# A change to a kernel

A Trainium2 kernel in raw Bass. Each change is traced through the code before it is run; then its result is given, and at the end why.

## The inputs

From the reference program:

~~~python
kernel_name = 'mk_flamingo_gated_d1_seqx_r8_34ac9a'
~~~

The reference program's inputs, by name, type and shape:

~~~text
x: float32 [16, 128, 256]
ctx_2048: float32 [16, 128, 256]
g_xattn: float32 [1]
g_ffn: float32 [1]
L0_xattn_ssm_kernel: float32 [16, 256]
L0_xattn_D: float32 [16]
L0_ffn_w_norm: float32 [256]
L0_ffn_w_router: float32 [256, 32]
L0_ffn_w_gate: float32 [32, 256, 176]
L0_ffn_w_up: float32 [32, 256, 176]
L0_ffn_w_down: float32 [32, 176, 256]
L0_ffn_sw_gate: float32 [256, 704]
L0_ffn_sw_up: float32 [256, 704]
L0_ffn_sw_down: float32 [704, 256]
L0_ffn_w_shared_gate: float32 [256, 1]
~~~

## The kernel

This version passes the check below. Parts that the changes do not touch are left out, as marked.

~~~python
from contextlib import ExitStack
import concourse.bass as bass
from concourse import mybir
F32 = mybir.dt.float32
F32R = mybir.dt.float32r
BF16 = mybir.dt.bfloat16
U32 = mybir.dt.uint32
ALU = mybir.AluOpType
ACT = mybir.ActivationFunctionType
AX = mybir.AxisListType
P = 128
B, S, L = 16, 128, 256
HD = 8
H = S // HD
G, GB = 4, 4
NP_ = H // 2
E, K, F = 32, 4, 176
FC = F // 2
CAP = 128
FS = 704
NF = FS // P
FR = FS - NF * P
NJ = NF + 1
UNITS = NJ + GB
ROW = L + E + 1
NR = E + 1
ACCR = B * S + CAP
KPAD = 384
KVR = 8
HPARTS = 4
NPRE, NW, NX, NO = 5, 16, 8, 8
CLOSE, TAIL = 24, 2
FAR = 1.0e6
LN_EPS, RMS_EPS = 1e-5, 1e-6
UNIT_AT = {(1, 6): 0, (1, 7): 1,
           (2, 0): 2, (2, 1): 3, (2, 2): 4, (2, 3): 5, (2, 4): 6, (2, 5): 7, (2, 6): 8, (2, 7): 9,
           (3, 0): 10, (3, 2): 11, (3, 3): 12, (3, 5): 13, (3, 6): 14, (3, 7): 15}
LATE = 16
UNITS_EXPERT = range(31, 40)
def flamingo_block(nc, x, ctx_in, g_xattn, g_ffn, ssm_kernel, ssm_D, w_norm, w_router, w_gate, w_up,
                   w_down, sw_gate, sw_up, sw_down, w_shared_gate, out):
    scratch_k = nc.dram_tensor("taps", [H, KPAD], F32).ap()
    buf = nc.dram_tensor("dispatched", [E * CAP, ROW], F32).ap()
    accs = [nc.dram_tensor(f"expert_sum{i}", [ACCR, L], F32).ap() for i in range(3)]
    with ExitStack() as stack:
        def sb(name, shape, dt=F32):
            return stack.enter_context(nc.sbuf_tensor(name, shape, dt))
        def ps(name, shape):
            return stack.enter_context(nc.psum_tensor(name, shape, F32))
        def sem(name):
            return stack.enter_context(nc.semaphore(name))
        def f32(ap):
            return ap.bitcast(F32)
        def parts(whole, sizes):
            at, got = 0, []
            for n in sizes:
                got.append(whole[:, at:at + n])
                at += n
            return got
        x_sb = sb("x_sb", [P, B, L])
        WGU, WD = 2 * 2 * F, 2 * L
        WSLOT = WGU + WD
# ... lines 63 to 66 left out
        TT = c[0].rearrange("m (h l) -> m h l", h=H)
# ... lines 68 to 70 left out
        Z = c[4].rearrange("l (a e j i) -> l a e j i", a=2, e=16, j=HD)
# ... lines 72 to 89 left out
        with nc.sbuf_tensor("shared", [P, sum(s_sizes)], F32) as shared:
            pass
        LO, HI = 0, 1
        act = sb("act", [P, NJ, GB * S])
        silu_s = sb("silu", [P, 2, GB * S])
# ... lines 95 to 101 left out
        rows = sb("rows", [P, 2, GB, ROW])
        wsg = sb("wsg", [P, 2])
        wn = sb("wn", [P, 2])
        ident = sb("ident", [P, P])
# ... lines 106 to 110 left out
        tok = sb("tok", [P, B])
# ... lines 112 to 129 left out
        lg = sb("lg", [P, GB, NR])
        mx = sb("mx", [P, GB, 8])
        ix = sb("ix", [P, GB, 8], U32)
        ixf = sb("ixf", [P, GB, 8])
        nmx = sb("nmx", [P, GB])
# ... lines 135 to 139 left out
        M = sb("M", [P, GB, E], BF16)
# ... lines 141 to 147 left out
        Y = ps("Y", [P, 4, 512])
        pg = ps("pg", [P, 512])
        pu = ps("pu", [P, 512])
        pd = ps("pd", [P, 512])
        pm = ps("pm", [P, 512])
        first_banks = [pg, pu, pd, pm]
        def k_bank(g, b):
            return first_banks[b] if g == 0 else pd[:, 0:2 * P]
        def q_bank(g, b):
            return Y[:, b] if g == 0 else pd[:, 2 * P:4 * P]
        def late_bank(t, half):
            return pd if t == G - 1 and half else pm
        def down_out(b):
            return (pg, pu)[b % 2][:, 0:L]
        def gu_out(e):
            return Y[:, e % 2, 0:2 * F]
        def xt_out(e):
            return Y[:, 2, 0:2 * CAP]
        def at_out(e):
            return pm[0:FC, 0:2 * CAP]
        def y_out(e):
            return (pd[:], Y[:, 3])[e % 2][:, 0:L]
        names = """ker_in k_zero taps_ready taps_out gate_in wr_in wn_in wr_ready sw_in swd_in w_high w_low
            buf_init acc_init z_ready ident_ready consts out_done tanh_done
            stats_ready rq_ready nbq_ready q_ready k_tr q_tr k_evac q_evac kv_ready conv_done y_used o_ready
            oT_done x1_half x1_ready powed nb_ready coef_ready xn_ready base_ready xn_tr xnT_f xnT_high xnT_low
            lg_done topk_ready ix_done exp_done m_ready rank_done rank_used dst_ready rows_ready
            gate_done up_done silu_done act_ready down_done down_used dve pool
            e_tr e_xT e_gu e_silu e_act e_atr e_aT e_y e_yout fin_add""".split()
        s = {n: sem(n) for n in names}
        x_sem = [sem(f"x_in{g}") for g in range(G)]
        ctx_sem = [sem(f"ctx_in{i}") for i in range(GB)]
        disp_sem = [sem(f"dispatched{t}") for t in range(G)]
        hankel_sem = [sem(f"hankel_in{i}") for i in range(HPARTS)]
        gu_sem = [sem(f"gate_up_weights_in{i}") for i in range(NW)]
        wd_sem = [sem(f"down_weights_in{i}") for i in range(NW)]
# ... lines 184 to 186 left out
        def sum_of(e):
            if e < CLOSE:
                return e % 3
            return e % 2 if e < E - TAIL else 0
        def adds_before(e):
            return 16 * sum(sum_of(i) == sum_of(e) for i in range(e))
        def all_added(a):
            return 16 * sum(sum_of(e) == a for e in range(E))
        def load_x(eng, g):
            eng.dma_start(x_sb[:, GB * g:GB * g + GB, :],
                          x[GB * g:GB * g + GB].rearrange("b s l -> s b l")).then_inc(x_sem[g], 16)
        def load_ctx(eng, t):
            eng.dma_start(ctx_st[:, t % GB, :], ctx_in[t]).then_inc(ctx_sem[t % GB], 16)
        block = stack.enter_context(nc.Block())
        @block.sync
        def _(sp):
# ... lines 203 to 213 left out
            def more_ctx(g):
                for t in range(GB * g, GB * g + GB):
                    sp.wait_ge(s["k_tr"], t - GB + 1)
                    load_ctx(sp, t)
            more_ctx(1)
# ... lines 219 to 236 left out
            def weights(e):
                w = e % NW
                for j, src in enumerate((w_gate, w_up)):
                    sp.dma_start(wgu[w][:, j], src[e].rearrange("(p c) f -> p c f", c=2)).then_inc(gu_sem[w], 16)
                sp.dma_start(wd[w], w_down[e].rearrange("(p c) f -> p c f", c=2)).then_inc(wd_sem[w], 16)
# ... lines 242 to 252 left out
            def load_xe(e):
                sp.dma_start(xe[:, e % NX, :], buf[e * CAP:(e + 1) * CAP, :]).then_inc(xe_sem[e % NX], 16)
# ... lines 255 to 258 left out
            PACE = [e + 3 * e // 4 for e in range(E - NW)]
# ... lines 260 to 267 left out
            def load_sum(a):
                sp.wait_ge(add_sem[a], all_added(a))
                for i in range(2 * G):
                    sp.dma_start(sums[a][:, i], accs[a][i * 2 * P:(i + 1) * 2 * P, :].rearrange("(b p) l -> p b l", p=P)
                                 ).then_inc(fin_sem[a][i], 16)
# ... lines 273 to 276 left out
            for i in range(2 * G):
                sp.wait_ge(s["fin_add"], i + 1)
                sp.dma_start(out[2 * i:2 * i + 2].rearrange("b s l -> s b l"), x_sb[:, 2 * i:2 * i + 2, :]).then_inc(s["out_done"], 16)
            sp.wait_ge(s["out_done"], 16 * 2 * G)
        @block.gpsimd
        def _(pool):
            n = [0]
            def link(ins):
                n[0] += 1
                ins.then_inc(s["pool"], 1)
                pool.wait_ge(s["pool"], n[0])
# ... lines 288 to 296 left out
            pool.tensor_copy(zrow[:, ROW - 1:ROW], ide[:, 0:1]).then_inc(s["z_ready"], 1)
            def query_pow(g):
                pool.wait_ge(s["stats_ready"], g + 1)
                pool.tensor_tensor(rq[:], vq[:], neg_half[:, 0:GB], ALU.pow).then_inc(s["rq_ready"], 1)
            def products(g, p):
                pool.wait_ge(s["k_evac"], GB * (g + 1))
                if g:
                    pool.wait_ge(s["conv_done"], NP_ * (g - 1) + p + 1)
                k = kT[:, g % 2, p]
                o = kv[:, p % KVR].rearrange("m e (a r t) -> m e a r t", a=3, r=4)
                for blk, (lo, hi) in enumerate(((0, 0), (0, 4), (4, 4))):
                    i0 = k[:, :, lo:lo + 4].rearrange("m e (r t) -> m e r t", t=1).broadcast_to([P, 16, 4, 4])
                    i1 = k[:, :, hi:hi + 4].rearrange("m e (t r) -> m e t r", t=1).broadcast_to([P, 16, 4, 4])
                    ins = pool.tensor_tensor(o[:, :, blk], i0, i1, ALU.mult)
                ins.then_inc(s["kv_ready"], 1)
            def send(t, i):
                if i == 0:
                    pool.wait_ge(s["buf_init"], 16)
                    pool.wait_ge(s["dst_ready"], t + 1)
                    pool.wait_ge(s["rows_ready"], t + 1)
                    pool.wait_ge(s["xn_ready"], t + 1)
                for j in range(2 * i, 2 * i + 2):
                    pool.indirect_dma_start(buf, bass.IndirectOffsetOnAxis(ap=dsu[:, t % 2, j:j + 1], axis=0),
                                            rows[:, t % 2, j // K, :], None, bounds_check=last_slot, oob_is_err=False
                                            ).then_inc(disp_sem[t], 16)
            def token_pow(t):
                pool.wait_ge(s["x1_ready"], t + 1)
                pool.tensor_tensor(rs[:].rearrange("p a b -> p (a b)"), vs[:].rearrange("p a b -> p (a b)"), neg_half[:],
                                   ALU.pow).then_inc(s["powed"], 1)
            def xn_low(t, c):
                pool.wait_ge(s["xnT_high"], 2 * t + c + 1)
                pool.tensor_tensor(xnT[LO][:, t % 2, c], xnT_f[:, c], f32(xnT[HI][:, t % 2, c]), ALU.subtract
                                   ).then_inc(s["xnT_low"], 1)
            query_pow(0)
            products(0, 0)
            products(0, 1)
            link(pool.memset(ones[:], 1.0))
            link(pool.affine_select(out=tri[:], in_=ones[:], compare_op=ALU.is_gt, fill=0.0, base=0,
                                    pattern=[[1, P]], channel_multiplier=-1))
            query_pow(1)
            products(0, 2)
            link(pool.iota(iota_e[:], pattern=[[1, E]], base=0, channel_multiplier=0, allow_small_or_imprecise_dtypes=True))
            link(pool.iota(slot0[:], pattern=[[CAP, E]], base=0, channel_multiplier=0, allow_small_or_imprecise_dtypes=True))
            link(pool.iota(limit[:], pattern=[[CAP, E]], base=CAP, channel_multiplier=0, allow_small_or_imprecise_dtypes=True))
            link(pool.iota(tok[:], pattern=[[S, B]], base=0, channel_multiplier=1, allow_small_or_imprecise_dtypes=True))
            link(pool.tensor_copy(carry[:], slot0[:]))
            pool.sem_inc(s["consts"], 1)
            for p in range(3, NP_):
                products(0, p)
            for c in range(2):
                pool.wait_ge(s["w_high"], c + 1)
                pool.tensor_tensor(swgu[LO][:, c], swgu_raw[:, c], f32(swgu[HI][:, c]), ALU.subtract).then_inc(s["w_low"], 1)
            query_pow(2)
            for p in range(4):
                products(1, p)
            for g in range(1, G):
                t = g - 1
                for p in range(NP_):
                    if g >= 2 and p < 7:
                        send(t - 1, p + 1)
                    if p < 4:
                        products(g, p + 4)
                    elif g + 1 < G:
                        products(g + 1, p - 4)
                    if p == 1:
                        token_pow(t)
                    if p == 3 and g + 2 < G:
                        query_pow(g + 2)
                    if p in (4, 5):
                        xn_low(t, p - 4)
                    if p == 7:
                        send(t, 0)
            for i in range(1, 5):
                send(G - 2, i)
            token_pow(G - 1)
            for i in range(5, 8):
                send(G - 2, i)
            for c in range(2):
                xn_low(G - 1, c)
            for i in range(8):
                send(G - 1, i)
            pool.wait_ge(s["acc_init"], 48)
            for e in range(E):
                a = sum_of(e)
                pool.wait_ge(s["e_yout"], e + 1)
                if adds_before(e):
                    pool.wait_ge(add_sem[a], adds_before(e))
                pool.indirect_dma_start(accs[a], bass.IndirectOffsetOnAxis(ap=ide[:, e % NO:e % NO + 1], axis=0),
                                        ye[:, e % NO, :], None, compute_op=ALU.add, bounds_check=last_row
                                        ).then_inc(add_sem[a], 16)
        @block.scalar
        def _(act_e):
            load_x(act_e, 0)
            for b in range(GB):
                load_ctx(act_e, b)
            def k_evac(g, b):
                act_e.wait_ge(s["k_tr"] if g == 0 else s["q_tr"], GB * g + b + 1)
                if g >= 2:
                    act_e.wait_ge(s["kv_ready"], NP_ * (g - 1))
                act_e.activation(kT[:, g % 2].rearrange("m p (c b h) i -> m c p b (h i)", c=2, b=GB)[:, :, :, b],
                                 k_bank(g, b)[:, 0:2 * P].rearrange("m (c p r) -> m c p r", c=2, p=NP_), ACT.Copy
                                 ).then_inc(s["k_evac"], 1)
            def q_evac(g, b):
                act_e.wait_ge(s["q_tr"], GB * g + b + 1)
                if g >= 2:
                    act_e.wait_ge(s["y_used"], NP_ * (g - 1))
                act_e.activation(qT[:, g % 2].rearrange("m p (h c b) i -> m c (p h) b i", c=2, b=GB)[:, :, :, b],
                                 q_bank(g, b)[:, 0:2 * P].rearrange("m (c h i) -> m c h i", c=2, i=HD), ACT.Copy
                                 ).then_inc(s["q_evac"], 1)
            def query(g, b):
                act_e.wait_ge(s["nbq_ready"], g)
                act_e.wait_ge(s["q_tr"], GB * (g - 1) + b + 1)
                act_e.activation(q_st[:, b].rearrange("p (c l) -> p c l", c=2)[:, :, ::-1],
                                 x_sb[:, GB * g + b].rearrange("p (c l) -> p c l", c=2), ACT.Identity,
                                 bias=nbq[:, g % 2, b:b + 1], scale=rqs[:, g % 2, b:b + 1]).then_inc(s["q_ready"], 1)
            def silu(n):
                gs, j = n // UNITS, n % UNITS
                if j >= NJ:
                    return
                k = NJ * gs + j
                act_e.wait_ge(s["gate_done"], k + 1)
                if k >= 2:
                    act_e.wait_ge(s["act_ready"], k - 1)
                if j < NF:
                    ins = act_e.activation(silu_s[:, k % 2], pg[:], ACT.Silu)
                else:
                    ins = act_e.activation(silu_s[P - FR:P, k % 2], pg[0:FR, :], ACT.Silu)
                ins.then_inc(s["silu_done"], 1)
            def token_rows(t):
                act_e.wait_ge(s["nb_ready"], t + 1)
                if t >= 2:
                    act_e.wait_ge(disp_sem[t - 2], 16 * GB * K)
                for b in range(GB):
                    ins = act_e.activation(rows[:, t % 2, b, 0:L], x_sb[:, GB * t + b], ACT.Identity,
                                           bias=nb1[:, b:b + 1], scale=rs[:, 1, b:b + 1])
                ins.then_inc(s["xn_ready"], 1)
            def xn_evac(t, c):
                act_e.wait_ge(s["xn_tr"], 2 * t + c + 1)
                if t:
                    act_e.wait_ge(s["lg_done"], t)
                    act_e.wait_ge(s["xnT_low"], 2 * t)
                act_e.activation(xnT_f[:, c], late_bank(t, c)[:], ACT.Copy, scale=wn[:, c:c + 1]).then_inc(s["xnT_f"], 1)
            def xn_high(t, c):
                act_e.wait_ge(s["xnT_f"], 2 * t + c + 1)
                if t >= 2:
                    act_e.wait_ge(s["gate_done"], NJ * (t - 1))
                act_e.activation(xnT[HI][:, t % 2, c], xnT_f[:, c], ACT.Copy).then_inc(s["xnT_high"], 1)
            def exps(t):
                act_e.wait_ge(s["topk_ready"], t + 1)
                for b in range(GB):
                    act_e.activation(ex[:, b, :], lg[:, b, 0:E], ACT.Exp, bias=nmx[:, b:b + 1], accum_out=esum[:, b:b + 1])
                act_e.activation(ez[:], lg[:, :, E], ACT.Exp, scale=-1.0).then_inc(s["exp_done"], 1)
            def base_rows(t):
                act_e.wait_ge(s["coef_ready"], t + 1)
                act_e.wait_ge(s["xn_ready"], t + 1)
                for b in range(GB):
                    xb = x_sb[:, GB * t + b]
                    ins = act_e.activation(xb, xb, ACT.Identity, bias=bb[:, b:b + 1], scale=ba[:, b:b + 1])
                ins.then_inc(s["base_ready"], 1)
            for b in range(GB):
                k_evac(0, b)
            for b in range(GB):
                q_evac(0, b)
            act_e.wait_ge(s["gate_in"], 32)
            act_e.activation(tg[:], gates[:], ACT.Tanh).then_inc(s["tanh_done"], 1)
            act_e.wait_ge(s["wr_in"], 32)
            act_e.activation(wr[:, :, E], wsg[:], ACT.Copy).then_inc(s["wr_ready"], 1)
            act_e.wait_ge(s["wn_in"], 16)
            for b in range(GB):
                query(1, b)
            for b in range(GB):
                k_evac(1, b)
                q_evac(1, b)
            act_e.wait_ge(s["sw_in"], 64)
            for c in range(2):
                act_e.activation(swgu[HI][:, c], swgu_raw[:, c], ACT.Copy).then_inc(s["w_high"], 1)
            query(2, 0)
            for g in range(1, G):
                t = g - 1
                for p in range(NP_):
                    if p < 4 and g + 1 < G:
                        k_evac(g + 1, p)
                        q_evac(g + 1, p)
                        if p < 3:
                            query(g + 1, p + 1)
                    if p == 7 and g + 2 < G:
                        query(g + 2, 0)
                    if p == 2:
                        token_rows(t)
                    if p == 3:
                        xn_evac(t, 0)
                    if (g, p) in UNIT_AT:
                        silu(UNIT_AT[g, p])
                    if p == 3:
                        xn_evac(t, 1)
                        for c in range(2):
                            xn_high(t, c)
                    if p == 4:
                        exps(t)
                    if p == 5:
                        base_rows(t)
            t = G - 1
            token_rows(t)
            xn_evac(t, 0)
            xn_evac(t, 1)
            exps(t)
            silu(LATE + 4)
            for c in range(2):
                xn_high(t, c)
            base_rows(t)
            for n in range(LATE + 5, UNITS_EXPERT[0]):
                silu(n)
            def e_xT(e):
                act_e.wait_ge(s["e_tr"], e + 1)
                if e >= 2:
                    act_e.wait_ge(s["e_gu"], e - 1)
                for c in range(2):
                    ins = act_e.activation(xeT[:, e % 2, c, :], xt_out(e)[:, c * P:(c + 1) * P], ACT.Copy, scale=wn[:, c:c + 1])
                ins.then_inc(s["e_xT"], 1)
            def e_silu(e):
                act_e.wait_ge(s["e_gu"], e + 1)
                if e >= 2:
                    act_e.wait_ge(s["e_act"], e - 1)
                act_e.activation(sge[:, e % 2, :], gu_out(e)[:, 0:F], ACT.Silu).then_inc(s["e_silu"], 1)
            e_xT(0)
            e_xT(1)
            for e in range(E):
                e_silu(e)
                if e + 2 < E:
                    e_xT(e + 2)
                if 1 <= e <= len(UNITS_EXPERT):
                    silu(UNITS_EXPERT[e - 1])
        @block.vector
        def _(dve):
            n = [0]
            def mark(ins):
                n[0] += 1
                ins.then_inc(s["dve"], 1)
                return n[0]
            def after(k):
                dve.wait_ge(s["dve"], k)
            def link(ins):
                after(mark(ins))
            def x_tile(g, b):
                return x_sb[:, GB * g + b]
# ... lines 542 to 545 left out
            def q_stats(g):
                dve.wait_ge(x_sem[g], 16)
                for b in range(GB):
                    ins = dve.bn_stats(st6[:, b, :], x_tile(g, b))
                link(ins)
                for b in range(GB):
                    ins = dve.bn_aggr(mvq[:, b, :], st6[:, b, :])
                link(ins)
                if g:
                    dve.wait_ge(s["rq_ready"], g)
                dve.tensor_scalar(vq[:], mvq[:, :, 1], LN_EPS, None, ALU.add).then_inc(s["stats_ready"], 1)
            def q_coef(g):
                dve.wait_ge(s["rq_ready"], g + 1)
                if g >= 3:
                    dve.wait_ge(s["q_ready"], GB * (g - 1))
                dve.tensor_copy(rqs[:, g % 2], rq[:])
                dve.scalar_tensor_tensor(out=nbq[:, g % 2], in0=mvq[:, :, 0], scalar=-1.0, in1=rq[:], op0=ALU.mult, op1=ALU.mult
                                         ).then_inc(s["nbq_ready"], 1)
            q_stats(0)
            dve.wait_ge(s["rq_ready"], 1)
            for b in range(GB):
                dve.tensor_scalar(q_st[:, b].rearrange("p (c l) -> p c l", c=2)[:, :, ::-1],
                                  x_tile(0, b).rearrange("p (c l) -> p c l", c=2), mvq[:, b, 0:1], rq[:, b:b + 1],
                                  ALU.subtract, ALU.mult).then_inc(s["q_ready"], 1)
            q_stats(1)
            def mult(g, p):
                k = NP_ * g + p
                dve.wait_ge(s["conv_done"], k + 1)
                if p == 0:
                    dve.wait_ge(s["q_evac"], GB * (g + 1))
                if k >= 2:
                    dve.wait_ge(s["o_ready"], k - 1)
                y = Y[:, 2 * (p % 2):2 * (p % 2) + 2, :].rearrange("l a (e n) -> l (a e) n", n=64)[:, :, 0:48]
                y = y.rearrange("l e (a r t) -> l e a r t", a=3, r=4)
                q = qT[:, g % 2, p]
                qs = [q[:, :, 4 * i:4 * i + 4].rearrange("l e (t r) -> l e t r", t=1) for i in range(2)]
                z = Z[:, p % 2]
                dve.tensor_tensor(z[:, :, 0:4, 0:4], y[:, :, 0], qs[0].broadcast_to([P, 16, 4, 4]), ALU.mult)
                dve.tensor_tensor(z[:, :, 4:8, 0:4], y[:, :, 1].rearrange("l e r t -> l e t r"),
                                  qs[0].broadcast_to([P, 16, 4, 4]), ALU.mult)
                dve.tensor_tensor(z[:, :, :, 4:8], y[:, :, 1:3].rearrange("l e a r t -> l e (a r) t"),
                                  qs[1].broadcast_to([P, 16, 8, 4]), ALU.mult).then_inc(s["y_used"], 1)
            def reduce(g, p):
                k = NP_ * g + p
                dve.wait_ge(s["y_used"], k + 1)
                if g >= 2:
                    dve.wait_ge(s["oT_done"], 2 * (g - 1))
                dve.tensor_reduce(oT[:, g % 2, :, 2 * HD * p:2 * HD * (p + 1)].rearrange("l e (a j) -> l a e j", a=2),
                                  Z[:, p % 2].rearrange("l (a e) j t -> l a e j t", a=2), AX.X, ALU.add).then_inc(s["o_ready"], 1)
            def use(n):
                gs, j = n // UNITS, n % UNITS
                k = NJ * gs + j
                if j < NJ:
                    dve.wait_ge(s["silu_done"], k + 1)
                    if j < NF:
                        dve.wait_ge(s["up_done"], NF * gs + j + 1)
                        ins = dve.tensor_tensor(act[:, j, :], silu_s[:, k % 2], pu[:], ALU.mult)
                    else:
                        ins = dve.tensor_tensor(act[0:FR, j, :], silu_s[P - FR:P, k % 2], pg[P - FR:P, :], ALU.mult)
                    ins.then_inc(s["act_ready"], 1)
                else:
                    b = j - NJ
                    dve.wait_ge(s["down_done"], GB * gs + b + 1)
                    dve.wait_ge(s["base_ready"], gs + 1)
                    dve.scalar_tensor_tensor(out=x_tile(gs, b), in0=down_out(b), scalar=sgf[:, gs, b:b + 1], in1=x_tile(gs, b),
                                             op0=ALU.mult, op1=ALU.add).then_inc(s["down_used"], 1)
            x1_mark, sgf_mark = {}, {}
            def x1(t, half):
                dve.wait_ge(s["oT_done"], 2 * t + half + 1)
                if t == 0 and half == 0:
                    dve.wait_ge(s["tanh_done"], 1)
                o = late_bank(t, half)[:].rearrange("p (b c l) -> p b c l", b=2, c=2)
                for i in range(2):
                    xt = x_tile(t, 2 * half + i).rearrange("p (c l) -> p c l", c=2)
                    ins = dve.scalar_tensor_tensor(out=xt, in0=o[:, i, :, ::-1], scalar=tg[:, 0:1], in1=xt,
                                                   op0=ALU.mult, op1=ALU.add)
                ins.then_inc(s["x1_half"], 1)
            def token_stats(t):
                dve.wait_ge(s["x1_half"], 2 * t + 2)
                for b in range(GB):
                    ins = dve.bn_stats(sx6[:, b, :], x_tile(t, b))
                x1_mark[t] = mark(ins)
            def token_vars(t):
                after(x1_mark[t])
                if t:
                    dve.wait_ge(s["coef_ready"], t)
                for b in range(GB):
                    ins = dve.bn_aggr(mv[:, b, :], sx6[:, b, :])
                link(ins)
                if t:
                    dve.wait_ge(s["powed"], t)
                dve.tensor_scalar(vs[:, 1], mv[:, :, 1], 1.0 + RMS_EPS, RMS_EPS * LN_EPS, ALU.mult, ALU.add)
                dve.tensor_scalar(vs[:, 0], mv[:, :, 1], LN_EPS, None, ALU.add).then_inc(s["x1_ready"], 1)
            def token_shift(t):
                dve.wait_ge(s["powed"], t + 1)
                if t:
                    dve.wait_ge(s["xn_ready"], t)
                dve.scalar_tensor_tensor(out=nb1[:], in0=mv[:, :, 0], scalar=-1.0, in1=rs[:, 1], op0=ALU.mult, op1=ALU.mult
                                         ).then_inc(s["nb_ready"], 1)
            def token_coef(t):
                if t:
                    dve.wait_ge(s["base_ready"], t)
                link(dve.tensor_scalar(ba[:], rs[:, 0], tg[:, 1:2], None, ALU.mult))
                link(dve.scalar_tensor_tensor(out=bb[:], in0=mv[:, :, 0], scalar=-1.0, in1=ba[:], op0=ALU.mult, op1=ALU.mult))
                dve.tensor_scalar(ba[:], ba[:], 1.0, None, ALU.add).then_inc(s["coef_ready"], 1)
            def top(t):
                dve.wait_ge(s["lg_done"], t + 1)
                if t:
                    dve.wait_ge(s["exp_done"], t)
                link(dve.tensor_copy(lg[:], pm[:, 0:GB * NR].rearrange("p (b n) -> p b n", b=GB)))
                for b in range(GB):
                    ins = dve.max(mx[:, b, :], lg[:, b, 0:E])
                link(ins)
                dve.tensor_scalar(nmx[:], mx[:, :, 0], -1.0, None, ALU.mult).then_inc(s["topk_ready"], 1)
            def top_index(t):
                for b in range(GB):
                    ins = dve.max_index(ix[:, b, :], mx[:, b, :], lg[:, b, 0:E])
                ins.then_inc(s["ix_done"], 1)
                dve.wait_ge(s["ix_done"], t + 1)
                link(dve.tensor_copy(ixf[:], ix[:]))
                link(dve.tensor_tensor(oh[:], iota_e[:].rearrange("p (a b e) -> p a b e", a=1, b=1).broadcast_to([P, GB, K, E]),
                                       ixf[:, :, 0:K].rearrange("p b (k e) -> p b k e", e=1).broadcast_to([P, GB, K, E]),
                                       ALU.is_equal))
            def top_masks(t):
                if t:
                    dve.wait_ge(s["rank_done"], t)
                with nc.allow_low_precision(reason="sums of zeros and at most one 1"):
                    dve.tensor_reduce(M[:], oh[:].rearrange("p b k e -> p b e k"), AX.X, ALU.add).then_inc(s["m_ready"], 1)
            def token_gates(t):
                dve.wait_ge(s["exp_done"], t + 1)
                if t >= 2:
                    dve.wait_ge(disp_sem[t - 2], 16 * GB * K)
                k = mark(dve.reciprocal(esum[:], esum[:]))
                dve.tensor_copy(rows[:, t % 2, :, L + E], tok[:, GB * t:GB * t + GB])
                j = mark(dve.tensor_scalar(ez[:], ez[:], 1.0, None, ALU.add))
                after(k)
                k = mark(dve.tensor_scalar(esum[:], esum[:], tg[:, 1:2], None, ALU.mult))
                after(j)
                j = mark(dve.reciprocal(ez[:], ez[:]))
                after(k)
                dve.tensor_tensor(rows[:, t % 2, :, L:L + E], ex[:],
                                  esum[:].rearrange("p (b e) -> p b e", e=1).broadcast_to([P, GB, E]), ALU.mult
                                  ).then_inc(s["rows_ready"], 1)
                after(j)
                sgf_mark[t] = mark(dve.tensor_scalar(sgf[:, t], ez[:], tg[:, 1:2], None, ALU.mult))
            def token_slots(t):
                dve.wait_ge(s["rank_done"], t + 1)
                first = carry[:].rearrange("p (b e) -> p b e", b=1).broadcast_to([P, GB, E])
                link(dve.tensor_tensor(rk[:], pm[:, 0:GB * E].rearrange("p (b e) -> p b e", b=GB), first, ALU.add))
                link(dve.tensor_tensor(ge[:], rk[:], limit[:].rearrange("p (b e) -> p b e", b=1).broadcast_to([P, GB, E]), ALU.is_ge))
                dve.tensor_tensor(carry[:], carry[:], pm[:, GB * E:(GB + 1) * E], ALU.add).then_inc(s["rank_used"], 1)
                link(dve.scalar_tensor_tensor(out=rk[:], in0=ge[:], scalar=FAR, in1=rk[:], op0=ALU.mult, op1=ALU.add))
                link(dve.tensor_tensor(pk[:], oh[:], rk[:].rearrange("p b (k e) -> p b k e", k=1).broadcast_to([P, GB, K, E]), ALU.mult))
                link(dve.tensor_reduce(dst[:], pk[:], AX.X, ALU.add))
                if t >= 2:
                    dve.wait_ge(disp_sem[t - 2], 16 * GB * K)
                dve.tensor_copy(dsu[:, t % 2], dst[:].rearrange("p b k -> p (b k)")).then_inc(s["dst_ready"], 1)
            for p in range(NP_):
                mult(0, p)
                if p:
                    reduce(0, p - 1)
                if p == 1:
                    q_coef(1)
                if p == 6:
                    q_stats(2)
            q_coef(2)
            dve.wait_ge(s["consts"], 1)
            for g in range(1, G):
                t = g - 1
                for p in range(NP_):
                    last = (g, p - 1) if p else (g - 1, NP_ - 1)
                    if last in UNIT_AT:
                        use(UNIT_AT[last])
                    reduce(*last)
                    mult(g, p)
                    if p == 0:
                        x1(t, 0)
# ... lines 723 to 726 left out
                    if p == 2:
                        token_shift(t)
                        token_coef(t)
                    if p == 3 and g + 2 < G:
                        q_stats(g + 2)
                    if p == 4:
                        top(t)
                        top_index(t)
                    if p == 5:
                        top_masks(t)
                        token_gates(t)
                        if g + 2 < G:
                            q_coef(g + 2)
                    if p == 6:
                        token_slots(t)
            t = G - 1
            reduce(t, NP_ - 1)
            use(LATE - 1)
            x1(t, 0)
            x1(t, 1)
            token_stats(t)
            token_vars(t)
            use(LATE)
            use(LATE + 1)
            token_shift(t)
            token_coef(t)
            use(LATE + 2)
            top(t)
            top_index(t)
            top_masks(t)
            use(LATE + 3)
            token_slots(t)
            token_gates(t)
            for k in range(LATE + 4, UNITS_EXPERT[0]):
                use(k)
            def e_act(e):
                dve.wait_ge(s["e_silu"], e + 1)
                if e >= 2:
                    dve.wait_ge(s["e_atr"], e - 1)
                dve.tensor_tensor(ae[:, e % 2, :], sge[:, e % 2, :], gu_out(e)[:, F:2 * F], ALU.mult).then_inc(s["e_act"], 1)
            def e_aT(e):
                dve.wait_ge(s["e_atr"], e + 1)
                if e >= 2:
                    dve.wait_ge(s["e_y"], e - 1)
                dve.tensor_copy(aeT[:, e % 2], at_out(e).rearrange("f (c n) -> f c n", c=2)).then_inc(s["e_aT"], 1)
            def e_yout(e):
                if e >= NO:
                    dve.wait_ge(add_sem[sum_of(e - NO)], adds_before(e - NO) + 16)
                dve.wait_ge(s["e_y"], e + 1)
                dve.tensor_copy(ide[:, e % NO:e % NO + 1], xe[:, e % NX, ROW - 1:ROW])
                dve.tensor_scalar(ye[:, e % NO, :], y_out(e), xe[:, e % NX, L + e:L + e + 1], None, ALU.mult
                                  ).then_inc(s["e_yout"], 1)
            e_act(0)
            e_act(1)
            e_aT(0)
            for e in range(E):
# ... lines 783 to 786 left out
                e_yout(e)
                if e < len(UNITS_EXPERT):
                    use(UNITS_EXPERT[e])
            def add_sum(a, i):
                dve.wait_ge(fin_sem[a][i], 16)
                xs = x_sb[:, 2 * i:2 * i + 2, :]
                return dve.tensor_tensor(xs, xs, sums[a][:, i], ALU.add)
# ... lines 794 to 800 left out
        def _(pe):
            def k_tr(g, b):
                pe.wait_ge(ctx_sem[b], 16 * (g + 1))
                if g:
                    pe.wait_ge(s["q_evac"], GB * g + b)
                for c in range(2):
                    ins = pe.transpose(k_bank(g, b)[:, c * P:(c + 1) * P], ctx_st[:, b, c * P:(c + 1) * P], ident[:])
                ins.then_inc(s["k_tr"], 1)
            def q_tr(g, b):
                pe.wait_ge(s["q_ready"], GB * g + b + 1)
                for c in range(2):
                    ins = pe.transpose(q_bank(g, b)[:, c * P:(c + 1) * P], q_st[:, b, c * P:(c + 1) * P], ident[:])
                ins.then_inc(s["q_tr"], 1)
            def conv(g, p):
                k = NP_ * g + p
                pe.wait_ge(s["kv_ready"], k + 1)
                if k >= 2:
                    pe.wait_ge(s["y_used"], k - 1)
                else:
                    pe.wait_ge(s["q_evac"], 2 * k + 2)
                for hh in range(2):
                    h = 2 * p + hh
                    if g == 0 and h % (H // HPARTS) == 0:
                        pe.wait_ge(hankel_sem[h // (H // HPARTS)], 16)
                    yv = Y[:, 2 * (p % 2) + hh, :].rearrange("l (c b n) -> l c b n", c=2, b=GB)[:, :, :, 0:48]
                    kvv = kv[:, p % KVR].rearrange("m (c b h) n -> m c b h n", c=2, b=GB)[:, :, :, hh]
                    pe.matmul(yv[:, 0], TT[:, h, P:L], kvv[:, 0], start=True, stop=True)
                    pe.matmul(yv[:, 1], TT[:, h, 0:P], kvv[:, 0], start=True, stop=False)
                    ins = pe.matmul(yv[:, 1], TT[:, h, P:L], kvv[:, 1], start=False, stop=True)
                ins.then_inc(s["conv_done"], 1)
            PARTS = ((HI, HI), (HI, LO), (LO, HI))
            def split_product(out_, gs, col):
                n = len(PARTS) * 2
                for k in range(n):
                    c = k // len(PARTS)
                    a, b = PARTS[k % len(PARTS)]
                    ins = pe.matmul(out_, swgu[a][:, c, col:col + P], xnT[b][:, gs % 2, c, :], start=(k == 0), stop=(k == n - 1))
                return ins
            def gate(gs, j):
                k = NJ * gs + j
                if j == 0:
                    pe.wait_ge(s["w_low"], 2)
                    pe.wait_ge(s["xnT_low"], 2 * gs + 2)
                    if gs:
                        pe.wait_ge(s["down_used"], GB * gs)
                if k:
                    pe.wait_ge(s["silu_done"], k)
                split_product(pg[:], gs, j * P if j < NF else 2 * NF * P).then_inc(s["gate_done"], 1)
            def up(gs, j):
                k = NJ * gs + j
                if j < NF:
                    if k:
                        pe.wait_ge(s["act_ready"], k)
                    split_product(pu[:], gs, (NF + j) * P).then_inc(s["up_done"], 1)
            def down(gs, b):
                if b == 0:
                    pe.wait_ge(s["swd_in"], 32)
                    pe.wait_ge(s["act_ready"], NJ * gs + NJ)
                if b >= 2:
                    pe.wait_ge(s["down_used"], GB * gs + b - 1)
                for j in range(NJ):
                    w = min(P, FS - j * P)
                    ins = pe.matmul(down_out(b), act[0:w, j, b * S:(b + 1) * S], swd[0:w, j, :], start=(j == 0), stop=(j == NJ - 1))
                ins.then_inc(s["down_done"], 1)
            def unit(n):
                gs, j = n // UNITS, n % UNITS
                if j < NJ:
                    gate(gs, j)
                    up(gs, j)
                else:
                    down(gs, j - NJ)
            def out_tr(t, half):
                pe.wait_ge(s["o_ready"], NP_ * t + NP_)
                if half and late_bank(t, half) is pm:
                    pe.wait_ge(s["x1_half"], 2 * t + 1)
                if t and half == 0:
                    pe.wait_ge(s["rank_used"], t)
                for i in range(2):
                    for c in range(2):
                        ins = pe.transpose(late_bank(t, half)[:, (2 * i + c) * P:(2 * i + c + 1) * P],
                                           oT[:, t % 2, c * GB + 2 * half + i, :], ident[:])
                ins.then_inc(s["oT_done"], 1)
            def xn_transposes(t, c):
                pe.wait_ge(s["xn_ready"], t + 1)
                if c and late_bank(t, c) is pm:
                    pe.wait_ge(s["xnT_f"], 2 * t + 1)
                for b in range(GB):
                    ins = pe.transpose(late_bank(t, c)[:, b * S:(b + 1) * S], rows[:, t % 2, b, c:L:2], ident[:])
                ins.then_inc(s["xn_tr"], 1)
            def logits(t):
                pe.wait_ge(s["wr_ready"], 1)
                pe.wait_ge(s["xnT_f"], 2 * t + 2)
                for b in range(GB):
                    for c in range(2):
                        ins = pe.matmul(pm[:, b * NR:(b + 1) * NR], xnT_f[:, c, b * S:(b + 1) * S], wr[:, c, :],
                                        start=(c == 0), stop=(c == 1))
                ins.then_inc(s["lg_done"], 1)
            def rank(t):
                pe.wait_ge(s["consts"], 1)
                pe.wait_ge(s["m_ready"], t + 1)
                for b in range(GB):
                    o = pm[:, b * E:(b + 1) * E]
                    pe.matmul(o, tri[:], M[:, b, :], start=True, stop=(b == 0))
                    for a in range(b):
                        pe.matmul(o, ones[:], M[:, a, :], start=False, stop=(a == b - 1))
                for a in range(GB):
                    ins = pe.matmul(pm[:, GB * E:(GB + 1) * E], ones[:], M[:, a, :], start=(a == 0), stop=(a == GB - 1))
                ins.then_inc(s["rank_done"], 1)
            pe.wait_ge(s["ident_ready"], 1)
            for b in range(GB):
                k_tr(0, b)
            for b in range(GB):
                q_tr(0, b)
            for p in range(NP_):
                conv(0, p)
                if 2 <= p < 6:
                    k_tr(1, p - 2)
                    q_tr(1, p - 2)
            conv(1, 0)
            for g in range(1, G):
                t = g - 1
                for p in range(NP_):
                    if p < NP_ - 1:
                        conv(g, p + 1)
                    elif g + 1 < G:
                        conv(g + 1, 0)
                    if p < 4 and g + 1 < G:
                        k_tr(g + 1, p)
                        q_tr(g + 1, p)
                    if p == 0:
                        out_tr(t, 0)
# ... lines 932 to 935 left out
                    if p == 6:
                        rank(t)
                    if (g, p) in UNIT_AT:
                        unit(UNIT_AT[g, p])
                    if p == 0:
                        out_tr(t, 1)
                    if p == 3:
                        xn_transposes(t, 1)
            t = G - 1
            out_tr(t, 0)
            out_tr(t, 1)
            unit(LATE)
            unit(LATE + 1)
            unit(LATE + 2)
            xn_transposes(t, 0)
            xn_transposes(t, 1)
            logits(t)
            unit(LATE + 3)
            gate(2, 0)
            rank(t)
            up(2, 0)
            for n in range(LATE + 5, UNITS_EXPERT[0]):
                unit(n)
            def x_tr(e):
                pe.wait_ge(xe_sem[e % NX], 16 * (e // NX) + 16)
                if e == 0:
                    pe.wait_ge(s["y_used"], NP_ * G)
                if e:
                    pe.wait_ge(s["e_xT"], e)
                for c in range(2):
                    ins = pe.transpose(xt_out(e)[:, c * P:(c + 1) * P], xe[:, e % NX, c:L:2], ident[:])
                ins.then_inc(s["e_tr"], 1)
            def gate_up_e(e):
                pe.wait_ge(gu_sem[e % NW], 32 * (e // NW) + 32)
                pe.wait_ge(s["e_xT"], e + 1)
                if e >= 2:
                    pe.wait_ge(s["e_act"], e - 1)
                for c in range(2):
                    ins = pe.matmul(gu_out(e), xeT[:, e % 2, c, :], wgu[e % NW][:, :, c, :], start=(c == 0), stop=(c == 1))
                ins.then_inc(s["e_gu"], 1)
            def a_tr(e):
                pe.wait_ge(s["e_act"], e + 1)
                if e == 0:
                    pe.wait_ge(s["rank_used"], G)
                else:
                    pe.wait_ge(s["e_aT"], e)
                for c in range(2):
                    ins = pe.transpose(at_out(e)[:, c * CAP:(c + 1) * CAP], ae[:, e % 2, c:F:2], ident[:])
                ins.then_inc(s["e_atr"], 1)
            def down_e(e):
                pe.wait_ge(wd_sem[e % NW], 16 * (e // NW) + 16)
                pe.wait_ge(s["e_aT"], e + 1)
                if e >= 2:
                    pe.wait_ge(s["e_yout"], e - 1)
                for c in range(2):
                    ins = pe.matmul(y_out(e), aeT[:, e % 2, c, :], wd[e % NW][:, c, :], start=(c == 0), stop=(c == 1))
                ins.then_inc(s["e_y"], 1)
# ... lines 993 to 1008 left out
_INS = ['x', 'ctx_2048', 'g_xattn', 'g_ffn', 'L0_xattn_ssm_kernel', 'L0_xattn_D', 'L0_ffn_w_norm', 'L0_ffn_w_router',
        'L0_ffn_w_gate', 'L0_ffn_w_up', 'L0_ffn_w_down', 'L0_ffn_sw_gate', 'L0_ffn_sw_up', 'L0_ffn_sw_down',
        'L0_ffn_w_shared_gate']
def kernel(**inputs):
# ... lines 1013 to 1018 left out
    for name in _INS:
        a = _np.ascontiguousarray(inputs[name])
        arrays[f"in_{name}_dram"] = a
        args.append(nc.dram_tensor(f"in_{name}_dram", a.shape, _mybir.dt.from_np(a.dtype), kind="ExternalInput").ap())
    args.append(nc.dram_tensor("out_0_dram", (B, S, L), F32, kind="ExternalOutput").ap())
# ... lines 1024 to 1027 left out
~~~

## The check

Each version is built for the chip and then run in the instruction-level simulator with its race detector on. The run must end, and the outputs must be finite and agree with the reference within bounds. A version can fail by a data race, a semaphore race, a deadlock, NaN or inf, wrong values, a read of memory that it has not written, or a refusal by the build. The simulator fills memory that was never written with NaN and refuses most reads of bytes that still belong to an earlier tile.

## Change 1, to the kernel above

~~~diff
--- before.py
+++ after.py
@@ -36,7 +36,8 @@
            (2, 0): 2, (2, 1): 3, (2, 2): 4, (2, 3): 5, (2, 4): 6, (2, 5): 7, (2, 6): 8, (2, 7): 9,
            (3, 0): 10, (3, 2): 11, (3, 3): 12, (3, 5): 13, (3, 6): 14, (3, 7): 15}
 LATE = 16
-UNITS_EXPERT = range(31, 40)
+WARM = 10
+UNITS_EXPERT = range(29, 40)
 def flamingo_block(nc, x, ctx_in, g_xattn, g_ffn, ssm_kernel, ssm_D, w_norm, w_router, w_gate, w_up,
                    w_down, sw_gate, sw_up, sw_down, w_shared_gate, out):
     scratch_k = nc.dram_tensor("taps", [H, KPAD], F32).ap()
@@ -171,7 +172,7 @@
             buf_init acc_init z_ready ident_ready consts out_done tanh_done
             stats_ready rq_ready nbq_ready q_ready k_tr q_tr k_evac q_evac kv_ready conv_done y_used o_ready
             oT_done x1_half x1_ready powed nb_ready coef_ready xn_ready base_ready xn_tr xnT_f xnT_high xnT_low
-            lg_done topk_ready ix_done exp_done m_ready rank_done rank_used dst_ready rows_ready
+            lg_done lg_ready nmx_ready topk_ready ix_done exp_done m_ready rank_done rank_used dst_ready rows_ready
             gate_done up_done silu_done act_ready down_done down_used dve pool
             e_tr e_xT e_gu e_silu e_act e_atr e_aT e_y e_yout fin_add""".split()
         s = {n: sem(n) for n in names}
@@ -343,12 +344,12 @@
             pool.sem_inc(s["consts"], 1)
             for p in range(3, NP_):
                 products(0, p)
+            query_pow(2)
+            for p in range(4):
+                products(1, p)
             for c in range(2):
                 pool.wait_ge(s["w_high"], c + 1)
                 pool.tensor_tensor(swgu[LO][:, c], swgu_raw[:, c], f32(swgu[HI][:, c]), ALU.subtract).then_inc(s["w_low"], 1)
-            query_pow(2)
-            for p in range(4):
-                products(1, p)
             for g in range(1, G):
                 t = g - 1
                 for p in range(NP_):
@@ -366,10 +367,10 @@
                         xn_low(t, p - 4)
                     if p == 7:
                         send(t, 0)
-            for i in range(1, 5):
+            for i in range(1, 4):
                 send(G - 2, i)
             token_pow(G - 1)
-            for i in range(5, 8):
+            for i in range(4, 8):
                 send(G - 2, i)
             for c in range(2):
                 xn_low(G - 1, c)
@@ -426,10 +427,12 @@
                 act_e.wait_ge(s["nb_ready"], t + 1)
                 if t >= 2:
                     act_e.wait_ge(disp_sem[t - 2], 16 * GB * K)
-                for b in range(GB):
-                    ins = act_e.activation(rows[:, t % 2, b, 0:L], x_sb[:, GB * t + b], ACT.Identity,
+                if t == 0:
+                    act_e.wait_ge(s["consts"], 1)
+                for b in range(GB):
+                    act_e.activation(rows[:, t % 2, b, 0:L], x_sb[:, GB * t + b], ACT.Identity,
                                            bias=nb1[:, b:b + 1], scale=rs[:, 1, b:b + 1])
-                ins.then_inc(s["xn_ready"], 1)
+                act_e.activation(rows[:, t % 2, :, L + E], tok[:, GB * t:GB * t + GB], ACT.Copy).then_inc(s["xn_ready"], 1)
             def xn_evac(t, c):
                 act_e.wait_ge(s["xn_tr"], 2 * t + c + 1)
                 if t:
@@ -441,8 +444,16 @@
                 if t >= 2:
                     act_e.wait_ge(s["gate_done"], NJ * (t - 1))
                 act_e.activation(xnT[HI][:, t % 2, c], xnT_f[:, c], ACT.Copy).then_inc(s["xnT_high"], 1)
+            def lg_copy(t):
+                act_e.wait_ge(s["lg_done"], t + 1)
+                if t:
+                    act_e.wait_ge(s["topk_ready"], t)
+                    act_e.wait_ge(s["ix_done"], t)
+                act_e.activation(lg[:], pm[:, 0:GB * NR].rearrange("p (b n) -> p b n", b=GB), ACT.Copy).then_inc(s["lg_ready"], 1)
             def exps(t):
                 act_e.wait_ge(s["topk_ready"], t + 1)
+                act_e.activation(nmx[:], mx[:, :, 0], ACT.Copy, scale=-1.0).then_inc(s["nmx_ready"], 1)
+                act_e.wait_ge(s["nmx_ready"], t + 1)
                 for b in range(GB):
                     act_e.activation(ex[:, b, :], lg[:, b, 0:E], ACT.Exp, bias=nmx[:, b:b + 1], accum_out=esum[:, b:b + 1])
                 act_e.activation(ez[:], lg[:, :, E], ACT.Exp, scale=-1.0).then_inc(s["exp_done"], 1)
@@ -457,16 +468,16 @@
                 k_evac(0, b)
             for b in range(GB):
                 q_evac(0, b)
+            for b in range(GB):
+                query(1, b)
+            for b in range(GB):
+                k_evac(1, b)
+                q_evac(1, b)
             act_e.wait_ge(s["gate_in"], 32)
             act_e.activation(tg[:], gates[:], ACT.Tanh).then_inc(s["tanh_done"], 1)
             act_e.wait_ge(s["wr_in"], 32)
             act_e.activation(wr[:, :, E], wsg[:], ACT.Copy).then_inc(s["wr_ready"], 1)
             act_e.wait_ge(s["wn_in"], 16)
-            for b in range(GB):
-                query(1, b)
-            for b in range(GB):
-                k_evac(1, b)
-                q_evac(1, b)
             act_e.wait_ge(s["sw_in"], 64)
             for c in range(2):
                 act_e.activation(swgu[HI][:, c], swgu_raw[:, c], ACT.Copy).then_inc(s["w_high"], 1)
@@ -485,13 +496,16 @@
                         token_rows(t)
                     if p == 3:
                         xn_evac(t, 0)
-                    if (g, p) in UNIT_AT:
+                    if (g, p) in UNIT_AT and p != 4:
                         silu(UNIT_AT[g, p])
                     if p == 3:
                         xn_evac(t, 1)
                         for c in range(2):
                             xn_high(t, c)
                     if p == 4:
+                        lg_copy(t)
+                        if (g, p) in UNIT_AT:
+                            silu(UNIT_AT[g, p])
                         exps(t)
                     if p == 5:
                         base_rows(t)
@@ -499,6 +513,7 @@
             token_rows(t)
             xn_evac(t, 0)
             xn_evac(t, 1)
+            lg_copy(t)
             exps(t)
             silu(LATE + 4)
             for c in range(2):
@@ -649,15 +664,14 @@
                 link(dve.scalar_tensor_tensor(out=bb[:], in0=mv[:, :, 0], scalar=-1.0, in1=ba[:], op0=ALU.mult, op1=ALU.mult))
                 dve.tensor_scalar(ba[:], ba[:], 1.0, None, ALU.add).then_inc(s["coef_ready"], 1)
             def top(t):
-                dve.wait_ge(s["lg_done"], t + 1)
+                dve.wait_ge(s["lg_ready"], t + 1)
                 if t:
                     dve.wait_ge(s["exp_done"], t)
-                link(dve.tensor_copy(lg[:], pm[:, 0:GB * NR].rearrange("p (b n) -> p b n", b=GB)))
                 for b in range(GB):
                     ins = dve.max(mx[:, b, :], lg[:, b, 0:E])
-                link(ins)
-                dve.tensor_scalar(nmx[:], mx[:, :, 0], -1.0, None, ALU.mult).then_inc(s["topk_ready"], 1)
+                ins.then_inc(s["topk_ready"], 1)
             def top_index(t):
+                dve.wait_ge(s["topk_ready"], t + 1)
                 for b in range(GB):
                     ins = dve.max_index(ix[:, b, :], mx[:, b, :], lg[:, b, 0:E])
                 ins.then_inc(s["ix_done"], 1)
@@ -676,7 +690,6 @@
                 if t >= 2:
                     dve.wait_ge(disp_sem[t - 2], 16 * GB * K)
                 k = mark(dve.reciprocal(esum[:], esum[:]))
-                dve.tensor_copy(rows[:, t % 2, :, L + E], tok[:, GB * t:GB * t + GB])
                 j = mark(dve.tensor_scalar(ez[:], ez[:], 1.0, None, ALU.add))
                 after(k)
                 k = mark(dve.tensor_scalar(esum[:], esum[:], tg[:, 1:2], None, ALU.mult))
@@ -700,12 +713,11 @@
                 if t >= 2:
                     dve.wait_ge(disp_sem[t - 2], 16 * GB * K)
                 dve.tensor_copy(dsu[:, t % 2], dst[:].rearrange("p b k -> p (b k)")).then_inc(s["dst_ready"], 1)
+            q_coef(1)
             for p in range(NP_):
                 mult(0, p)
                 if p:
                     reduce(0, p - 1)
-                if p == 1:
-                    q_coef(1)
                 if p == 6:
                     q_stats(2)
             q_coef(2)
@@ -750,14 +762,13 @@
             use(LATE + 1)
             token_shift(t)
             token_coef(t)
-            use(LATE + 2)
             top(t)
             top_index(t)
             top_masks(t)
-            use(LATE + 3)
+            use(LATE + 2)
+            token_gates(t)
             token_slots(t)
-            token_gates(t)
-            for k in range(LATE + 4, UNITS_EXPERT[0]):
+            for k in range(LATE + 3, UNITS_EXPERT[0]):
                 use(k)
             def e_act(e):
                 dve.wait_ge(s["e_silu"], e + 1)
@@ -911,11 +922,13 @@
                 k_tr(0, b)
             for b in range(GB):
                 q_tr(0, b)
+            for i in range(WARM):
+                pe.transpose(Y[:, 3, 0:P], ident[:], ident[:])
             for p in range(NP_):
                 conv(0, p)
-                if 2 <= p < 6:
-                    k_tr(1, p - 2)
-                    q_tr(1, p - 2)
+                if 1 <= p < 5:
+                    k_tr(1, p - 1)
+                    q_tr(1, p - 1)
             conv(1, 0)
             for g in range(1, G):
                 t = g - 1
@@ -946,15 +959,12 @@
             out_tr(t, 1)
             unit(LATE)
             unit(LATE + 1)
-            unit(LATE + 2)
             xn_transposes(t, 0)
             xn_transposes(t, 1)
             logits(t)
-            unit(LATE + 3)
-            gate(2, 0)
+            unit(LATE + 2)
             rank(t)
-            up(2, 0)
-            for n in range(LATE + 5, UNITS_EXPERT[0]):
+            for n in range(LATE + 3, UNITS_EXPERT[0]):
                 unit(n)
             def x_tr(e):
                 pe.wait_ge(xe_sem[e % NX], 16 * (e // NX) + 16)
~~~

### Trace

1. The diff, hunk by hunk.
 - Constants: `WARM = 10`; `UNITS_EXPERT` goes from 31..39 to 29..39.
 - Names: semaphores `lg_ready` and `nmx_ready` are added.
 - Pool: `query_pow(2)` and `products(1, 0..3)` move ahead of the `swgu[LO]` subtract. In the tail, `token_pow(G - 1)` moves one `send` earlier.
 - ACT `token_rows`: it now writes `rows[:, t % 2, :, L + E]` from `tok`, waits `consts` at t = 0, and increments `xn_ready` on that copy.
 - ACT: new `lg_copy` (PSUM `pm` to `lg`). `exps` now makes `nmx`.
 - ACT prologue: `query(1)`, `k_evac(1)` and `q_evac(1)` move ahead of the gate, router and norm waits.
 - ACT loop and tail: `lg_copy` is inserted, and the p = 4 silu moves.
 - DVE: `top` loses its copy, its links and `nmx`; `top_index` waits on `topk_ready`; `token_gates` loses the `tok` copy; `q_coef(1)` goes first; the tail order changes.
 - PE: ten transposes into `Y[:, 3, 0:P]`; `k_tr(1)`/`q_tr(1)` one trip earlier; the tail units are reordered.

2. Unit arithmetic. NF = 704 // 128 = 5, NJ = 6, UNITS = 10. Units 16-19 are downs of group 1, 20-25 gates of group 2, 26-29 its downs, 30-35 gates of group 3, 36-39 its downs. `silu(29)` returns at once because j = 9. The PE lines that place `UNITS_EXPERT` in the expert loop are left out. In the printed parts PE, ACT and DVE all use `UNITS_EXPERT[0]` = 29 as the end, so units 19..28 stay in the tail on each.

3. Semaphore total: 12 + 7 + 12 + 12 + 11 + 8 + 10 = 72 names. The printed lists add 4 + 4 + 4 + 4 + 16 + 16 = 48, and the indexed uses of `xe_sem`, `add_sem` and `fin_sem` suggest 8 + 3 + 24 = 35 more. That is 155, below the 256 on the core, of which some are reserved.

4. Pool prologue: can moving the subtract stall? `products(1, 0)` waits `k_evac` at 8, and ACT does `k_evac(1)` before it waits on `sw_in`. `query_pow(2)` waits `stats_ready` at 3, from `q_stats(2)` after `mult(0, 6)`, whose `products(0, 6)` come earlier on Pool. No cycle.

5. ACT prologue with `q_coef(1)` first. `q_coef(1)` waits `rq_ready` at 2, that is `query_pow(1)`, which needs `stats_ready` at 2 from `q_stats(1)`, earlier on DVE. `query(1, b)` waits `nbq_ready` at 1 and `q_tr` at b + 1. PE after `conv(0, 1)` runs `k_tr(1, 0)`, which waits `q_evac` at 4, then `q_tr(1, 0)`, which waits `q_ready` at 5 from `query(1, 0)`. `k_tr(1, 1)` waits `q_evac` at 5 from `q_evac(1, 0)`. Each of those steps is reachable in order.

6. `lg_copy`. At t = 1 it waits `lg_done` at 2, `topk_ready` at 1 and `ix_done` at 1, so both DVE readers of the old `lg` are finished. ACT's own reader `exps(0)` precedes the `xn_evac` that led to `lg_done`. Could `rank(t)` overwrite `pm` under the copy? It waits `m_ready` at t + 1, made by DVE after `top` waited `lg_ready`, so that closes.

7. `nmx` and `mx`. `dve.max` writes `mx`, and `top_index` waits `topk_ready` before `max_index` reads it. `exps` waits `topk_ready`, writes `nmx`, then waits `nmx_ready` at t + 1 before the bias reads. The next `dve.max` waits `exp_done` at t. The chain is complete.

8. `rows[..., L + E]`. `tok` is written by a linked iota before `sem_inc(s["consts"], 1)`, and ACT waits `consts` at t = 0. `send` waits `xn_ready`, now on the tok copy. Reuse of slot t % 2 is held by `disp_sem[t - 2]` at 16 * 4 * 4 = 256. Sound.

9. Tail. PE: units 16 and 17, transposes, `logits(3)`, unit 18, `rank(3)`, units 19.. . DVE: `use(16)`, `use(17)`, `top`, `top_index`, `top_masks`, `use(18)`, `token_gates`, `token_slots`, `use(19)`. Unit 18 (b = 2) waits `down_used` at 5, given by `use(16)`. `rank(3)` waits `m_ready` at 4, given before `use(18)`. Unit 19 waits 6, from `use(17)`. Gate 20 waits 8, from `use(19)`. ACT's `silu(20)` comes after `exps(3)`, whose `topk_ready` needs none of these. No cycle. The Pool shift of `token_pow(3)` waits `x1_ready` at 4, and DVE's path to it needs no `send(2, 4)`.

10. The warm-up transposes:
 `for i in range(WARM): pe.transpose(Y[:, 3, 0:P], ident[:], ident[:])`
 Is bank `Y[:, 3]` free there? `q_bank(g, b)` returns `Y[:, b]` for g = 0, so `q_tr(0, 3)`, just issued, wrote `Y[:, 3, 0:128]` for c = 0 and `Y[:, 3, 128:256]` for c = 1. It increments `q_tr` to 4 on the second.

11. The reader is ACT's `q_evac(0, 3)`: it waits `q_tr` at GB * 0 + 3 + 1 = 4 and then copies `q_bank(0, 3)[:, 0:2 * P]`, all 256 columns, into `qT`. The ten transposes follow `q_tr(0, 3)` on PE with no wait between. ACT first has to run `q_evac(0, 0..2)`, and it starts the fourth only after the same `q_tr` increment that releases PE.

12. Could some earlier wait protect it? PE's last waits are `q_ready` at 1..4 inside `q_tr(0, b)`, raised by DVE's `tensor_scalar` on `q_st`; none follows from `q_evac`. The line that keeps convolution output off these banks is `pe.wait_ge(s["q_evac"], 2 * k + 2)`: `conv(0, 0)` waits 2 for Y banks 0 and 1, `conv(0, 1)` waits 4 for banks 2 and 3. Both stand after the warm loop. So writes of `Y[:, 3, 0:128]` are unordered with ACT's read of the same bytes.

13. Consequence. The Trainium skill's PSUM page says TensorE writes land in issue order, so the ten writes come after the real transpose, and that a TensorE write against a ScalarE read of one bank and quadrant is a collision that hardware does not arbitrate. If the warm write lands first, the query half for batch 3 becomes the identity, with finite wrong values; but the race itself is there on any timing.

14. Forecast. Steps 4 to 9 give no printed fault. Step 12 leaves a PE write and an ACT read of one PSUM bank with no ordering, met in the prologue on every schedule, before any wrong output can be compared. The race detector is expected to report it first; wrong values come second.

Verdict before the run: it fails with a data race (chance of passing: 3 in 100).

### Result

The version failed with a data race.

~~~text
PsumBankConflict: PSUM bank conflict (core 0): Activation READ(Y) and the earlier PE WRITE(Y) both use PSUM bank 3, partitions 0-31, and nothing orders them: the earlier instruction is PE instruction #26 and engine Activation is only synchronized with PE instructions through #16.
Prior Instruction I-2399 :  PE Matmult out=[dt.float32@Y_set+1536:[[2048, 128], [1, 128]]] in=[dt.float32@ident_set:[[128, 128], [1, 128]], dt.float32@ident_set:[[128, 128], [1, 128]]] start_tensor_calc=True stop_tensor_calc=True is_transpose=True tile_size=(128, 128) tile_position=(0, 0) 
Current Instruction I-742 : ACT Activation wait:S[q_tr]>=4 out=[dt.float32@arena_set+6168:[[20480, 128], [32, 2], [64, 16], [1, 8]]] in=[dt.float32@Y_set+1536:[[2048, 128], [1, 256]], 0, 1, 0] func=ActivationFunctionType.Copy  update:S[q_evac]++1
~~~

## Trying a fix

Steps 10 to 12 found this fault: PE instruction #26 is the last of the ten warm-up writes to `Y` bank 3, and Activation, synchronized through #16, reads that bank in `q_evac(0, 3)`. The warm-up needs a bank whose reader is finished. `pg` qualifies after `k_evac` reaches 1, and its next use is `gate(0, 0)`.

~~~diff
--- before.py
+++ after.py
@@ -923,6 +923,7 @@
             for b in range(GB):
                 q_tr(0, b)
+            pe.wait_ge(s["k_evac"], 1)
             for i in range(WARM):
-                pe.transpose(Y[:, 3, 0:P], ident[:], ident[:])
+                pe.transpose(pg[:, 0:P], ident[:], ident[:])
             for p in range(NP_):
                 conv(0, p)
~~~

`k_evac(0, 0)` is the only early reader of `pg`, and the new wait puts the warm-up after it. Later readers of `pg` wait on PE work that follows. The wait adds no cycle, since `k_evac(0, 0)` needs only the first `k_tr`, and later increments by ACT follow the counted one. The remaining risk is a second fault in the reordered tail or in the left-out expert loop, which now starts at unit 29; the printed waits make it modest. Chance of passing: 86 in 100.

The patched version passed the check.

The pass bears out that the reported pair is gone, since the warm-up no longer writes `Y` bank 3, that its writes to `pg` are ordered after `k_evac(0, 0)`, and that nothing the fault hid fails the check; the patched version was not run on a chip. The patch cures the fault and keeps all ten transposes. It gives up their start before `k_evac(0, 0)` ends, but `conv(0, 0)` already waits for four `k_evac` through `kv_ready`. The moved hunks passed only together, and the expert loop's PE lines are left out.

## Why change 1 failed

Deciding rule: accesses by two engines to one PSUM bank and quadrant must be ordered. The message applies it, and the Trainium skill's PSUM page states it.

In the kernel before the change the next writer of that bank was `conv(0, 1)`, held by `pe.wait_ge(s["q_evac"], 2 * k + 2)`, which is 4. A chip would be harmed if the accesses overlap: the same page reports an unarbitrated collision with wrong reads.

The trace in hindsight. Steps 10 to 12 decided it, and the message confirms their pair.

Step 11 is false in "the same `q_tr` increment that releases PE": no printed PE line waits on `q_tr`. PE issues the warm transposes directly after its own `q_tr(0, 3)`, and in the printed code only ACT waits for that increment. Step 9's "needs none of these" is too broad: `top(3)`, which raises `topk_ready` to 4, stands after `use(16)` and `use(17)` on DVE, though not after `use(18)` or `use(19)`, so its finding of no cycle stands.

Step 3's 35 extra semaphores are inferred, since some declarations are left out; step 2 notes the omitted PE expert loop. The patched version keeps the changes that steps 4 to 9 closed, so those doubts are settled for the check.

To carry over. When a TensorE write such as a dummy warm-up transpose is added, check that it is ordered with every access by another engine to the same PSUM bank and quadrant, for example by a wait, direct or through other engines, on the bank's last reader; an increment by an earlier producer covers only the writes before it.
